# A change to a kernel

A Trainium2 kernel in raw Bass. Each change is traced through the code before it is run; then its result is given, and at the end why.

## The inputs

From the reference program:

~~~python
kernel_name = 'mk_prb_d2_jaxref_r8_92b0a2'
~~~

The reference program's inputs, by name, type and shape:

~~~text
L0_attn_x: float32 [1, 2048, 128]
L0_attn_norm_weight: float32 [128]
L0_attn_Wk: float32 [64, 128]
L0_attn_Wv: float32 [128, 128]
L0_attn_Wq: float32 [64, 128]
L0_attn_eta: float32 [64]
L0_attn_Wout: float32 [128, 128]
L0_ffn_w_gate: float32 [128, 16]
L0_ffn_w_noise: float32 [128, 16]
L0_ffn_W1: float32 [16, 128, 256]
L0_ffn_b1: float32 [16, 256]
L0_ffn_W2: float32 [16, 256, 128]
L0_ffn_b2: float32 [16, 128]
L1_attn_wq: float32 [1, 128, 128]
L1_attn_wk: float32 [1, 128, 128]
L1_attn_wv: float32 [1, 128, 128]
L1_attn_wo: float32 [128, 128]
L1_ffn_w1_w: float32 [512, 128]
L1_ffn_w1_s: float32 [512]
L1_ffn_w2_w: float32 [512, 128]
L1_ffn_w2_s: float32 [512]
L1_ffn_h1_w: float32 [512, 512]
L1_ffn_h1_s: float32 [512]
L1_ffn_h2_w: float32 [512, 512]
L1_ffn_h2_s: float32 [512]
L1_ffn_w3_w: float32 [128, 512]
L1_ffn_w3_s: float32 [128]
~~~

## The kernel

This version passes the check below. Parts that the changes do not touch are left out, as marked.

~~~python
from contextlib import ExitStack
import numpy as np
import concourse.bass as bass
from concourse import mybir
ALU = mybir.AluOpType
ACT = mybir.ActivationFunctionType
AX = mybir.AxisListType
F32 = mybir.dt.float32
I32 = mybir.dt.int32
F16 = mybir.dt.float16
P = 128
T, D = 2048, 128
NT = T // P
F = 64
HALF = 16
S = T // HALF
L = 2 * HALF
W = S - 1
SH = S // 2 + 1
N = float(F * D)
BANK = 512
EPS_LN, EPS_RMS, ETA_MIN = 1e-5, 1e-6, 1e-6
EXPERT = 1
EH = 256
HID = 512
TOLERANCE = 2.0 ** -12
HT4 = HID // P
ROT = 64
ZC = 256
LOW = 2.0 ** 11
LIMIT = 2.0 ** 15
C_ID, C_CAUSAL, C_ONES, C_END = 0, 128, 256, 384
RW = L + 2
R_N, R_0, R_CD, R_D, R_G, R_T, R_Q, R_B, R_R, R_E, R_X = range(L, L + 11)
R_Z = R_R + (R_R - R_D)
R_END = R_Z + 1
SCAN = R_X - R_N + 1
EO_STEP = 19
EH_LATE = 4
POOL_STEP = 8
def shape_constants():
    c = np.zeros((P, C_END), np.float32)
    i = np.arange(P)
    c[:, C_ID:C_ID + P] = np.eye(P)
    c[:, C_CAUSAL:C_CAUSAL + P] = np.where(i[None, :] > i[:, None], -1e30, 0.0)
    c[:, C_ONES:C_ONES + P] = 1.0
    return c
class Order:
    def __init__(self, engine, semaphore):
        self.engine, self.semaphore, self.n, self.offset = engine, semaphore, 0, 0
    def did(self, instruction):
        instruction.then_inc(self.semaphore, 1)
        self.n += 1
        return self.n
    def need(self, n):
        self.engine.wait_ge(self.semaphore, n + self.offset)
def program(nc, a, out):
    with ExitStack() as ctx:
        def sb(name, shape, dt=F32):
            return ctx.enter_context(nc.sbuf_tensor(name, shape, dt))
        def sem(name):
            return ctx.enter_context(nc.semaphore(name))
        x = sb("x", [P, NT, D])
        xn = sb("xn", [P, NT, D])
        xT = sb("xT", [P, T])
        con = sb("con", [P, C_END])
        ident = con[:, C_ID:C_ID + P]
        ones = con[:, C_ONES:C_ONES + P]
        wkT = sb("wkT", [P, F])
        wvT = sb("wvT", [P, D])
        wqT = sb("wqT", [P, F])
        woutT = sb("woutT", [P, D])
        normw = sb("normw", [P, 1])
        etac = sb("etac", [P, 1])
        w1e = sb("w1e", [P, EH])
        w2e = sb("w2e", [P, 2, D])
        b1e = sb("b1e", [P, 2])
        b2e = sb("b2e", [1, D])
        st = sb("st", [P, NT, 6])
        mv = sb("mv", [P, NT, 2])
        lnt = sb("lnt", [P, 7, NT])
        mxb = sb("mxb", [P, 40])
        rsums = sb("rsums", [P, 40])
        small = sb("small", [P, 40])
        arena = sb("arena", [P, 45000])
        at = [0]
        def take(n):
            at[0] += n
            return arena[:, at[0] - n:at[0]]
        wturn, wswap, wskip, wvT2, wo, WVO, s3 = (take(P) for _ in range(7))
        w1T, w2T, w3T = (take(HID) for _ in range(3))
        w3T = w3T.rearrange("p (m e) -> p m e", m=HT4)
        s1, s2, sh1, sh2, s1h, s12 = (take(HT4) for _ in range(6))
        a_tab = at[0]
        HT = take(2 * T).rearrange("p (h t) -> p h t", h=2)
        cosT, sinT = arena[:, a_tab:a_tab + T], arena[:, a_tab + T:a_tab + 2 * T]
        a_blocks = at[0]
        KU = take(SH * 2 * L).rearrange("p (c t i) -> p c t i", c=SH, t=2)
        UXf = take(SH * 2 * (HALF + 1))
        UX = UXf.rearrange("p (c h j) -> p c h j", c=SH, h=2)
        VT = take(T + HALF)
        VXf = take(S * (HALF + 1))
        VX = VXf.rearrange("p (s j) -> p s j", s=S)
        xrT = take(T)
        KE = take(SH * HALF)
        QT, QE = take(T // 2), xT[:, 0:T // 2]
        XR = arena[:, at[0]:at[0] + T].rearrange("p (n d) -> p n d", n=NT)
        Gf = take((HALF + 1) * S)
        G = Gf.rearrange("p (j s) -> p j s", j=HALF + 1)
        CC = take(6 * (L + 1) * L)[0:W].rearrange("p (q j t) -> p q j t", q=6, j=L + 1)
        GG = take(L * L)[0:W].rearrange("p (j t) -> p j t", j=L)
        VC = take(L * L)[0:W].rearrange("p (j l) -> p j l", j=L)
        tmpA, tmpB = (Gf[0:W, L * L * i:L * L * (i + 1)].rearrange("p (j t) -> p j t", j=L) for i in range(2))
        tmpC, tmpD = (xrT[0:W, L * L * i:L * L * (i + 1)].rearrange("p (j t) -> p j t", j=L) for i in range(2))
        tmpE, tmpF = (VXf[0:W, L * L * i:L * L * (i + 1)].rearrange("p (j t) -> p j t", j=L) for i in range(2))
        tmpK, tmpS = (q[0:W, 0:L * L].rearrange("p (j t) -> p j t", j=L) for q in (KE, UXf))
        STf = take(R_END * RW)[0:W]
        ST = STf.rearrange("p (r t) -> p r t", t=RW)
        lane = take(12 * L)[0:W].rearrange("p (r t) -> p r t", t=L)
        VB, MM, KD, FD, M2, MR, MZ, DVS, VJJ, SB, T0, T1 = range(12)
        SG = take(L * SCAN)[0:W].rearrange("p (j k) -> p j k", k=SCAN)
        WS = take(L * SCAN)[0:W].rearrange("p (j k) -> p j k", k=SCAN)
        HG = take((L + 1) * 3)[0:W].rearrange("p (j k) -> p j k", k=3)
        S3 = take(L * 3)[0:W].rearrange("p (j k) -> p j k", k=3)
        SQ = take(L)[0:W]
        U, P2 = take(L)[0:W], take(2 * L)[0:W].rearrange("p (r t) -> p r t", r=2)
        sc = take(16)
        rh, bound, agree = sc[0:W, 2:4], sc[0:W, 4:5], sc[0:W, 5:6]
        wcol, negm = sc[0:L, 6:7], sc[0:L, 7:8]
        wts, c0, c1 = take(L)[0:W], take(HALF)[0:W], take(L)[0:W]
        U32, UW, WM = (take(F)[0:L] for _ in range(3))
        VW, WSUM = (take(D)[0:L] for _ in range(2))
        MW = take(D)
        a_oj = at[0]
        OJf = take(sum(n * n for n in range(L - 1)))
        OJ, o_ = [], 0
        for j in range(L - 2):
            n_ = L - 2 - j
            OJ.append(OJf[0:W, o_:o_ + n_ * n_].rearrange("p (l t) -> p l t", l=n_))
            o_ += n_ * n_
        KF = OJf[0:F, 0:T]
        MS, MQ, DIAG = OJf[0:F, 2 * T:2 * T + D], OJf[0:F, 2 * T + D:2 * T + 2 * D], OJf[:, 2 * T + 2 * D:2 * T + 3 * D]
        MT = OJf[:, 2 * T + 3 * D:2 * T + 3 * D + F]
        g_ = OJf[:, 2 * T + 4 * D:2 * T + 4 * D + 16]
        vt, dv_, d2, sp_ = (g_[:, i:i + 1] for i in range(4))
        kt, su, rs, r2, mean, var, sd, rinv_ = (g_[0:F, i:i + 1] for i in range(4, 12))
        b_at = [a_blocks]
        def second(n):
            b_at[0] += n
            return arena[:, b_at[0] - n:b_at[0]]
        w1H, w1L, w2H, w2L = (second(HID // 2).bitcast(F16) for _ in range(4))
        w3H, w3L = (second(HID // 2).bitcast(F16).rearrange("p (m e) -> p m e", m=HT4) for _ in range(2))
        h1H, h1L, h2H, h2L = (second(HT4 * HID // 2).bitcast(F16).rearrange("p (k o) -> p k o", k=HT4) for _ in range(4))
        xH, xL = (second(T // 2).bitcast(F16) for _ in range(2))
        qT1, kT1 = second(T), second(T)
        V1 = second(T).rearrange("p (n e) -> p n e", n=NT)
        hAf, hBf = second(HT4 * T), second(HT4 * T)
        hAH, hAL, hBH, hBL = (h[:, i * HT4 * T // 2:(i + 1) * HT4 * T // 2].bitcast(F16).rearrange("p (m t) -> p m t", m=HT4)
                              for h in (hAf, hBf) for i in range(2))
        Pr = [second(T) for _ in range(2)]
        PT = [second(T), xn[:, :, :].rearrange("p n d -> p (n d)")]
        assert max(b_at[0], at[0]) <= 45000, (b_at, at)
        TURN = [hBf[:, T * c:T * c + 2 * BANK].rearrange("p (k t) -> p k t", k=2) for c in range(2)]
        xd = hBf[:, T + 2 * BANK:T + 3 * BANK]
        h1S, h2S = (hBf[:, c:c + HT4 * HID].rearrange("p (k o) -> p k o", k=HT4) for c in (2 * T, 0))
        WC = [hBf[:, T + HID * i:T + HID * (i + 1)] for i in range(4)]
        gate_ = [hBf[:, 3 * T + ZC * i:3 * T + ZC * (i + 1)] for i in range(8)]
        TH, ZA, ZG, zd = gate_[0:3], gate_[3:6] + [second(ZC) for _ in range(3)], gate_[6], gate_[7]
        NZ = len(ZA)
        FP, RP = ([q[:, BANK * i:BANK * (i + 1)] for i in range(4)] for q in (qT1, kT1))
        fin, ysc = V1, Pr[0]
        def weights_of(i):
            return (w1T, w2T, w3T.rearrange("p m e -> p (m e)"))[i] if i < 3 else (h1S, h2S)[(i - 3) // 4][:, (i - 3) % 4, :]
        h1G, h2G = (q.rearrange("p (k o) -> p k o", k=HT4) for q in (qT1, kT1))
        gA, gB, gC, gz = (hAf[:, T * i:T * (i + 1)].rearrange("p (m t) -> p m t", m=HT4) for i in range(4))
        gT = hBf[:, 0:T].rearrange("p (m t) -> p m t", m=HT4)
        s12a, tern, ends = small[:, 0:HT4], small[:, 4:15], small[:, 16:16 + 3 * HT4]
        sums, reach, tmax, top_, ends_ok, fits = small[:, 28:30], small[:, 30:32], small[:, 32:33], small[:, 33:34], small[:, 34:35], small[:, 35:36]
        low_scale = small[:, 36:37]
        mxs, nbs, rsum, rinv = (lnt[:, i, :] for i in range(2, 6))
        PS = ctx.enter_context(nc.psum_tensor("PS", [P, 8, BANK], F32))
        flag = sb("flag", [1, 1], I32)
        fits_flag = sb("fits_flag", [1, 1], I32)
        x_in = [sem(f"x_in{c}") for c in range(4)]
        early_in, eta_in, moe_in, late_in = sem("early_in"), sem("eta_in"), sem("moe_in"), sem("late_in")
        dve_order, act_order, pool_order, loop_order = (
            sem(n) for n in ("dve_order", "act_order", "pool_order", "loop_order"))
        var_ready, sd_ready = sem("var_ready"), sem("sd_ready")
        xr_ready, xn_ready, set_once = sem("xr_ready"), sem("xn_ready"), sem("set_once")
        xrt_done, xrt_act, xrt_dve = sem("xrt_done"), sem("xrt_act"), sem("xrt_dve")
        k_done, v_done, kphi_act, vt_ready, vx_ready = sem("k_done"), sem("v_done"), sem("kphi_act"), sem("vt_ready"), sem("vx_ready")
        eta_set, k_ready, ku_ready, ku_act = sem("eta_set"), sem("k_ready"), sem("ku_ready"), sem("ku_act")
        vgram_done, vgram_act, gram_done, gram_act, gram_dve, lanes_done, lanes_act = (
            sem(n) for n in ("vgram_done", "vgram_act", "gram_done", "gram_act", "gram_dve", "lanes_done", "lanes_act"))
        xnt_done, xnt_act, eh_done, eh_act, eo_done = (sem(n) for n in ("xnt_done", "xnt_act", "eh_done", "eh_act", "eo_done"))
        q_done, qphi_act, q_ready = sem("q_done"), sem("qphi_act"), sem("q_ready")
        last_done, last_act, mrow_ready, neg_done, neg_act = (sem(n) for n in ("last_done", "last_act", "mrow_ready", "neg_done", "neg_act"))
        vc_ready, oj_ready, b_ready, sb_ready, rows_set, outer_ready = (
            sem(n) for n in ("vc_ready", "oj_ready", "b_ready", "sb_ready", "rows_set", "outer_ready"))
        ssq_ready, sigma_ready, w_ready, h_ready = sem("ssq_ready"), sem("sigma_ready"), sem("w_ready"), sem("h_ready")
        wts_ready, wcol_done, uw_ready, mw_done, mw_act = (sem(n) for n in ("wts_ready", "wcol_done", "uw_ready", "mw_done", "mw_act"))
        c0_ready, shift_done, agree_ready, count_done, flag_set = (sem(n) for n in ("c0_ready", "shift_done", "agree_ready", "count_done", "flag_set"))
        c2_ready, sq_act, step_ready, t_ready = (sem(n) for n in ("c2_ready", "sq_act", "step_ready", "t_ready"))
        ao_done, x1_ready = sem("ao_done"), sem("x1_ready")
        token_ready, state_ready, pred_done, d2_ready, ss_done, s_ready = (
            sem(n) for n in ("token_ready", "state_ready", "pred_done", "d2_ready", "ss_done", "s_ready"))
        rows_ready, sum_done, sq_rows_ready, sq_done, var_s_ready, sd_s_ready = (
            sem(n) for n in ("rows_ready", "sum_done", "sq_rows_ready", "sq_done", "var_s_ready", "sd_s_ready"))
        gmt_done, gmt_act, gmw_done, gmw_act = (sem(n) for n in ("gmt_done", "gmt_act", "gmw_done", "gmw_act"))
        tab_in, small_in, h_in = sem("tab_in"), sem("small_in"), [sem(f"h_in{i}") for i in range(2)]
        var2_ready, sd2_ready, shift_ready, xn2_act, xn2_dve, xt2_done, xt2_act = (
            sem(n) for n in ("var2_ready", "sd2_ready", "shift_ready", "xn2_act", "xn2_dve", "xt2_done", "xt2_act"))
        wvo_done, wvo_act, turn_done, skip_done, skip_act, rope_dve, turned_dve, turned_pool = (
            sem(n) for n in ("wvo_done", "wvo_act", "turn_done", "skip_done", "skip_act", "rope_dve", "turned_dve", "turned_pool"))
        v1_done, v1_act = sem("v1_done"), sem("v1_act")
        s_done, bias_ready, p_ready, pt_done, pt_act, pv_done, pv_read = (
            sem(n) for n in ("s_done", "bias_ready", "p_ready", "pt_done", "pt_act", "pv_done", "pv_read"))
        z_done, tanh_ready, hA_ready = sem("z_done"), sem("tanh_ready"), sem("hA_ready")
        g1_done, g1_act, g2_done, g2_act, y_done, out_ready = (
            sem(n) for n in ("g1_done", "g1_act", "g2_done", "g2_act", "y_done", "out_ready"))
        scales_ready = sem("scales_ready")
        w16_ready, xh_act, xl_ready, gate_high, gate_low, wsq_act, wc_ready, tern_ready, rest_ready, low_ready = (
            sem(n) for n in ("w16_ready", "xh_act", "xl_ready", "gate_high", "gate_low", "wsq_act", "wc_ready", "tern_ready", "rest_ready", "low_ready"))
        sums_ready, sums_done, reach_ready, fits_ready, fits_done, fits_set = (sem(n) for n in ("sums_ready", "sums_done", "reach_ready", "fits_ready", "fits_done", "fits_set"))
        gw_in, gz_done, gt_ready, ga_ready, gh_done, gb_ready, gy_done, gy_read, net_order = (
            sem(n) for n in ("gw_in", "gz_done", "gt_ready", "ga_ready", "gh_done", "gb_ready", "gy_done", "gy_read", "net_order"))
        out_sem, out_again = sem("out_sem"), sem("out_again")
        def bank(b, rows=P, cols=BANK):
            return PS[0:rows, b, 0:cols]
        def groups_of(t):
            before = sum((u + 4) // 4 for u in range(t))
            return [(before + k, c, min(4, t + 1 - c)) for k, c in enumerate(range(0, t + 1, 4))]
        NU = HT4 * T // ZC
        counts = [2] * 16
        first = np.cumsum([0] + counts)
        banks = [(6, 3, 2)] * 8 + [(6, 3)] * 4 + [(6,)] * 4
        GATE_EARLY = [range(first[t], first[t] + min(counts[t], len(banks[t]))) for t in range(NT)] + [()]
        GATE_LATE = [range(GATE_EARLY[t].stop, first[t + 1]) for t in range(NT)] + [()]
        GATE_BANK = [banks[t][k % len(banks[t])] for t in range(NT) for k in range(counts[t])]
        GATE_AFTER = [max([w for w in range(u) if GATE_BANK[w] == GATE_BANK[u]], default=None) for u in range(NU)]
        assert len(GATE_BANK) == NU
        V_RUNS = [(b, s0, min(26, S - s0)) for b, s0 in zip((7, 2, 3, 5, 6), range(0, S, 26))]
        KU_RUNS = [(b, c0, min(15, SH - c0)) for b, c0 in zip((4, 7, 0, 1, 2), range(0, SH, 15))]
        K2 = BANK // HALF
        BLOCKS = [(slice(0, HALF), slice(0, L)), (slice(HALF, L), slice(HALF, L))]
        LANE_RUNS = [(0, 5, 0), (5, 5, 0), (10, 5, 0), (15, 2, 0), (17, 5, 1), (22, 5, 1), (27, 5, 1), (32, 1, 1)]
# ... lines 247 to 278 left out
        def general_path(engine, run):
            engine.wait_ge(flag_set, 1)
            agreed = engine.value_load(flag[0:1, 0:1], min_val=0, max_val=1)
            with engine.If(agreed == 0):
                run()
        def network_general_path(engine, run):
            engine.wait_ge(fits_set, 1)
            fit = engine.value_load(fits_flag[0:1, 0:1], min_val=0, max_val=1)
            with engine.If(fit == 0):
                run()
# ... lines 289 to 318 left out
            def values_gram(r):
                b, s0, cnt = V_RUNS[r]
                pe.wait_ge(vt_ready, min((s0 + cnt) * HALF // BANK, 3) + 1)
                pe.wait_ge(vx_ready, (s0 + cnt - 1) * HALF // BANK + 1)
                if r >= 1:
                    pe.wait_ge(vt_ready, 4)
                if r >= 3:
                    pe.wait_ge(k_ready, 2)
                for s in range(s0, s0 + cnt):
                    i = mm(PS[0:L, b, (s - s0) * (HALF + 1):(s - s0 + 1) * (HALF + 1)], VT[:, HALF * s:HALF * s + L], VX[:, s, :], start=True, stop=True)
                i.then_inc(vgram_done, 1)
# ... lines 330 to 425 left out
            def normed(c):
                b = 4 * ((c + 1) % 2)
                pe.wait_ge(xn2_act, 2 * c + 2)
                pe.wait_ge(xn2_dve, 2 * c + 2)
                if c >= 2:
                    pe.wait_ge(xt2_act, c - 1)
                for n in range(4 * c, 4 * c + 4):
                    i = tr(PS[:, b, (n % 4) * P:(n % 4 + 1) * P], xn[:, n, :], ident)
                i.then_inc(xt2_done, 1)
            def projected(c):
                b = 4 * ((c + 1) % 2)
                xc = xT[:, c * BANK:(c + 1) * BANK]
                pe.wait_ge(xt2_act, c + 1)
                if c >= 2:
                    pe.wait_ge(rope_dve, 2 * c - 2)
                    pe.wait_ge(skip_act, 2 * c - 2)
                mm(bank(b + 2), wturn, xc, start=True, stop=True).then_inc(turn_done, 1)
                mm(bank(b + 3), wswap, xc, start=True, stop=True).then_inc(turn_done, 1)
                mm(bank(b + 1), wskip, xc, start=True, stop=True).then_inc(skip_done, 1)
            def values(c):
                b = (4, 0, 5, 1)[c]
                pe.wait_ge(*((xt2_act, c + 3) if c < 2 else (skip_act, 2 * c + 2)))
                for n in range(4 * c, 4 * c + 4):
                    i = mm(PS[:, b, (n % 4) * P:(n % 4 + 1) * P], xT[:, n * P:(n + 1) * P], WVO, start=True, stop=True)
                i.then_inc(v1_done, 1)
# ... lines 451 to 489 left out
            def turn_round(t, gi, c, cnt):
                pe.wait_ge(p_ready, gi + 1)
                if gi >= 2:
                    pe.wait_ge(pt_act, gi - 1)
                for b in range(c, c + cnt):
                    i = tr(PS[:, 4 + gi % 2, (b - c) * P:(b - c + 1) * P], Pr[t % 2][:, b * P:(b + 1) * P], ident)
                i.then_inc(pt_done, 1)
            def weighted(t, gi, c, cnt):
                pe.wait_ge(pt_act, gi + 1)
                if c == 0:
                    (pe.wait_ge(pv_read, t) if t else pe.wait_ge(reach_ready, 2))
                for b in range(c, c + cnt):
                    i = mm(PS[:, 7, (t % 4) * D:(t % 4 + 1) * D], PT[t % 2][:, b * P:(b + 1) * P], V1[:, b, :], start=(b == 0), stop=(b == t))
                if c + cnt > t:
                    i.then_inc(pv_done, 1)
# ... lines 505 to 577 left out
        def _(act):
# ... lines 579 to 607 left out
            def values_gram(r):
                b, s0, cnt = V_RUNS[r]
                act.wait_ge(vgram_done, r + 1)
                f(G[2 * L:3 * L, :, s0:s0 + cnt].rearrange("p j s -> p s j"), PS[0:L, b, 0:cnt * (HALF + 1)].rearrange("p (s j) -> p s j", s=cnt),
                  ACT.Copy).then_inc(vgram_act, 1)
            def keys_gram(r):
                b, c0, cnt = KU_RUNS[r]
                act.wait_ge(gram_done, r + 1)
                for h in range(2):
                    first, end = max(c0, h), min(c0 + cnt, SH - 1 + h)
                    i = f(G[0:2 * L, :, first + h * (S - SH):end + h * (S - SH)].rearrange("p j s -> p s j"),
                          PS[0:2 * L, b, 0:cnt * 2 * (HALF + 1)].rearrange("p (c h j) -> p c h j", c=cnt, h=2)[:, first - c0:end - c0, h, :], ACT.Copy)
                i.then_inc(gram_act, 1)
# ... lines 621 to 652 left out
            def hidden(h, ch):
                act.wait_ge(eh_done, 4 * h + ch + 1)
                f(HT[:, h, ch * BANK:(ch + 1) * BANK], bank((4, 0)[h] + ch), ACT.Relu, bias=b1e[:, h:h + 1]).then_inc(eh_act, 1)
            act.wait_ge(moe_in, 64)
            for h in range(2):
                for ch in range(4):
                    if (h, ch) == (0, 0):
                        act.wait_ge(c2_ready, 2)
                        for js, ts in BLOCKS:
                            f(tmpB[:, js, ts], CC[:, 5, 1:L + 1, :][:, js, ts], ACT.Square).then_inc(sq_act, 1)
                    if 4 * h + ch < 8 - EH_LATE:
                        hidden(h, ch)
            act.wait_ge(set_once, 15)
            for j in range(L):
# ... lines 667 to 671 left out
                if j < L - 1:
                    w = WS[:, j, SCAN - 1:SCAN]
                    f(ST[:, R_E, j + 1:j + 2], w, ACT.Copy, scale=1.0 + EPS_LN)
                    f(ST[:, R_X, j + 2:j + 3], w, ACT.Copy, scale=-EPS_LN)
                if j < EH_LATE:
                    hidden(1, 4 - EH_LATE + j)
            act.wait_ge(wvo_done, 1)
            f(WVO, PS[:, 7, 0:D], ACT.Copy).then_inc(wvo_act, 1)
# ... lines 680 to 682 left out
            def general():
                with act.Fori(0, T) as t:
                    act.wait_ge(ss_done, t + 1)
                    f(sp_, PS[:, 6, 0:1], ACT.Sqrt).then_inc(s_ready, 1)
                    act.wait_ge(var_s_ready, t + 1)
                    f(sd, var, ACT.Sqrt).then_inc(sd_s_ready, 1)
                act.wait_ge(gmt_done, 1)
                f(MT, PS[:, 4, 0:F], ACT.Copy).then_inc(gmt_act, 1)
                act.wait_ge(gmw_done, 1)
                for h0 in (0, F):
                    f(MW[h0:h0 + F, :], PS[0:F, 7, 0:D], ACT.Copy).then_inc(gmw_act, 1)
            general_path(act, general)
            def deviations(h):
                half = slice(8 * h, 8 * h + 8)
                act.wait_ge(var2_ready, h + 1)
                f(lnt[:, 1, half], lnt[:, 0, half], ACT.Sqrt).then_inc(sd2_ready, 1)
            def normed(c):
                for n in range(4 * c, 4 * c + 2):
                    f(xn[:, n, :], x[:, n, :], ACT.Identity, scale=lnt[:, 1, n:n + 1], bias=lnt[:, 6, n:n + 1]).then_inc(xn2_act, 1)
            def transposed(c):
                act.wait_ge(xt2_done, c + 1)
                f(xT[:, c * BANK:(c + 1) * BANK], bank(4 * ((c + 1) % 2)), ACT.Copy).then_inc(xt2_act, 1)
            def high(c):
                f(xH[:, c * BANK:(c + 1) * BANK], xT[:, c * BANK:(c + 1) * BANK], ACT.Copy).then_inc(xh_act, 1)
# ... lines 707 to 730 left out
            def tanh(u):
                act.wait_ge(z_done, u + 1)
                if u == 0:
                    act.wait_ge(scales_ready, 2)
                if u >= 3:
                    act.wait_ge(hA_ready, u - 2)
                f(TH[u % 3], PS[:, GATE_BANK[u], 0:ZC], ACT.Tanh, scale=s1h[:, u % HT4:u % HT4 + 1]).then_inc(tanh_ready, 1)
# ... lines 738 to 754 left out
            def turned_back(t):
                for gi, c, cnt in groups_of(t):
                    act.wait_ge(pt_done, gi + 1)
                    f(PT[t % 2][:, c * P:(c + cnt) * P], PS[:, 4 + gi % 2, 0:cnt * P], ACT.Copy).then_inc(pt_act, 1)
                    yield
# ... lines 760 to 792 left out
            def network():
                with act.Fori(0, 4) as c:
                    for m in range(HT4):
                        act.wait_ge(gz_done, c * HT4 + m + 1)
                        f(gT[:, m, :], bank(m), ACT.Tanh, scale=s1h[:, m:m + 1]).then_inc(gt_ready, 1)
                    for i, (b0, dst, s_) in enumerate(((0, gB, sh1), (4, gC, sh2))):
                        for m in range(HT4):
                            act.wait_ge(gh_done, c * 2 * HT4 + i * HT4 + m + 1)
                            f(dst[:, m, :], bank(b0 + m), ACT.Gelu, scale=s_[:, m:m + 1]).then_inc(gb_ready, 1)
# ... lines 802 to 824 left out
            def outer(dst, a_, b_):
                for js, ts in BLOCKS:
                    sh = [W, js.stop - js.start, ts.stop - ts.start]
                    tt(dst[:, js, ts], a_[:, js].unsqueeze(2).broadcast_to(sh), b_[:, ts].unsqueeze(1).broadcast_to(sh), ALU.mult).then_inc(outer_ready, 1)
            def product(dst, a_, b_):
                for js, ts in BLOCKS:
                    tt(dst[:, js, ts], a_[:, js, ts], b_[:, js, ts], ALU.mult).then_inc(outer_ready, 1)
# ... lines 832 to 852 left out
            def low_part(low, value, high, rest, cols):
                o.need(o.did(tt(rest, value, high, ALU.subtract)))
                return tt(low, rest, low_scale.broadcast_to([P, cols]), ALU.mult)
# ... lines 856 to 869 left out
            def gate_parts(u):
                m, c = u % HT4, u // HT4
                cols = slice(c * ZC, (c + 1) * ZC)
                pool.wait_ge(gate_high, u + 1)
                if u:
                    pool.wait_ge(gate_low, u)
                low_part(hAL[:, m, cols], ZA[u % NZ], hAH[:, m, cols], zd, ZC).then_inc(gate_low, 1)
            def weights(i):
                pool.wait_ge(wsq_act, i + 1)
                o.need(o.did(tt(WC[i % 4], WC[i % 4], weights_of(i), ALU.mult)))
                tt(WC[i % 4], WC[i % 4], weights_of(i), ALU.subtract).then_inc(wc_ready, 1)
# ... lines 881 to 885 left out
            def network():
                pool.wait_ge(y_done, 4)
                pool.dma_start(h1G, a["h1_T"]).then_inc(gw_in, 16)
                pool.dma_start(h2G, a["h2_T"]).then_inc(gw_in, 16)
                pool.wait_ge(gy_read, 4)
                pool.wait_ge(out_sem, 64)
                pool.dma_start(out_dram, fin).then_inc(out_again, 16)
                pool.wait_ge(out_again, 16)
            network_general_path(pool, network)
        @block.vector
        def _(dve):
# ... lines 897 to 899 left out
            R = [lane[:, i, :] for i in range(12)]
            def last():
                need(o.n)
            def statistics(h):
                for n in range(8 * h, 8 * h + 8):
                    if n % 4 == 0:
                        dve.wait_ge(x_in[n // 4], 16)
                    did(v.bn_stats(st[:, n, :], x[:, n, :]))
                last()
                for n in range(8 * h, 8 * h + 8):
                    did(v.bn_aggr(mv[:, n, :], st[:, n, :]))
                last()
                did(v.tensor_scalar(lnt[:, 0, 8 * h:8 * h + 8], mv[:, 8 * h:8 * h + 8, 1], EPS_LN, None, ALU.add))
                v.tensor_scalar(lnt[:, 1, 8 * h:8 * h + 8], mv[:, 8 * h:8 * h + 8, 1], 1.0 + EPS_RMS, EPS_RMS * EPS_LN, ALU.mult, ALU.add).then_inc(var_ready, 1)
            def rms_normed(h):
                dve.wait_ge(sd_ready, h + 1)
                did(v.reciprocal(lnt[:, 0:2, 8 * h:8 * h + 8], lnt[:, 0:2, 8 * h:8 * h + 8]))
                last()
                for n in range(8 * h, 8 * h + 8):
                    v.tensor_scalar(XR[:, n, :], x[:, n, :], mv[:, n, 0:1], lnt[:, 1, n:n + 1], ALU.subtract, ALU.mult).then_inc(xr_ready, 1)
# ... lines 920 to 937 left out
            def values(ch):
                dve.wait_ge(v_done, ch + 1)
                v.tensor_copy(VT[:, ch * BANK:(ch + 1) * BANK], bank(ch)).then_inc(vt_ready, 1)
            def keys(h):
                c0, c1, d0 = ((0, K2, 0), (K2, SH, K2 - 1))[h]
                z = PS[:, 4:7, :].rearrange("p b c -> p (b c)")[:, c0 * HALF:c1 * HALF].rearrange("p (c i) -> p c i", i=HALF)
                dve.wait_ge(kphi_act, h + 1)
                v.scalar_tensor_tensor(out=KU[:, c0:c1, 0, 0:HALF], in0=z, scalar=0.0, in1=KE[:, c0 * HALF:c1 * HALF].rearrange("p (c i) -> p c i", i=HALF),
                                       op0=ALU.max, op1=ALU.add).then_inc(k_ready, 1)
                dve.wait_ge(k_ready, h + 1)
                v.tensor_copy(KU[:, d0:c1 - 1, 0, HALF:L], KU[:, d0 + 1:c1, 0, 0:HALF]).then_inc(ku_ready, 1)
                for hf in range(2):
                    h0 = slice(F * hf, F * hf + F)
                    v.tensor_scalar(UX[h0, c0:c1, hf, 0:HALF], KU[h0, c0:c1, 0, 0:HALF], etac[h0, 0:1], None, ALU.mult).then_inc(ku_ready, 1)
# ... lines 952 to 970 left out
            def diagonal(m, first=0, right=0):
                return m.rearrange("p j t -> p (j t)")[:, first * (L + 1) + right:L * L - right * L:L + 1]
            def rows_of(r, js, ts):
                return R[r][:, js].unsqueeze(2).broadcast_to([W, js.stop - js.start, ts.stop - ts.start])
            def columns_of(r, js, ts):
                return r[:, ts].unsqueeze(1).broadcast_to([W, js.stop - js.start, ts.stop - ts.start])
# ... lines 977 to 1144 left out
            def first_block(b):
                xb = x[:, 4 * b:4 * b + 4, :].rearrange("p n d -> p (n d)")
                dve.wait_ge(ao_done, b + 1)
                v.tensor_tensor(xb, xb, bank(b), ALU.add).then_inc(x1_ready, 1)
            def statistics(b):
                dve.wait_ge(x1_ready, b + 1)
                for n in range(4 * b, 4 * b + 4):
                    did(v.bn_stats(st[:, n, :], x[:, n, :]))
            def variances(h):
                need(o.n)
                for n in range(8 * h, 8 * h + 8):
                    did(v.bn_aggr(mv[:, n, :], st[:, n, :]))
                need(o.n)
                v.tensor_scalar(lnt[:, 0, 8 * h:8 * h + 8], mv[:, 8 * h:8 * h + 8, 1], EPS_LN, None, ALU.add).then_inc(var2_ready, 1)
            def shifts(h):
                half = slice(8 * h, 8 * h + 8)
                dve.wait_ge(sd2_ready, h + 1)
                need(did(v.reciprocal(lnt[:, 1, half], lnt[:, 1, half])))
                v.scalar_tensor_tensor(out=lnt[:, 6, half], in0=mv[:, half, 0], scalar=-1.0, in1=lnt[:, 1, half], op0=ALU.mult, op1=ALU.mult).then_inc(shift_ready, 1)
            def normed(c):
                for n in range(4 * c + 2, 4 * c + 4):
                    v.tensor_scalar(xn[:, n, :], x[:, n, :], mv[:, n, 0:1], lnt[:, 1, n:n + 1], ALU.subtract, ALU.mult).then_inc(xn2_dve, 1)
# ... lines 1167 to 1201 left out
            def gate(u):
                m, c = u % HT4, u // HT4
                dve.wait_ge(tanh_ready, u + 1)
                if u:
                    dve.wait_ge(hA_ready, u)
                if u >= NZ:
                    dve.wait_ge(gate_low, u - NZ + 1)
                need(did(v.scalar_tensor_tensor(out=ZG, in0=TH[u % 3], scalar=1.0, in1=PS[:, GATE_BANK[u], 0:ZC], op0=ALU.add, op1=ALU.mult)))
                v.scalar_tensor_tensor(out=ZA[u % NZ], in0=PS[:, GATE_BANK[u], ZC:2 * ZC], scalar=s12[:, m:m + 1], in1=ZG,
                                       op0=ALU.mult, op1=ALU.mult).then_inc(hA_ready, 1)
                dve.wait_ge(hA_ready, u + 1)
                v.tensor_copy(hAH[:, m, c * ZC:(c + 1) * ZC], ZA[u % NZ]).then_inc(gate_high, 1)
# ... lines 1214 to 1295 left out
INPUTS = ["L0_attn_x", "L0_attn_norm_weight", "L0_attn_eta", "L0_ffn_W1", "L0_ffn_W2", "L0_ffn_b2", "L1_attn_wo", "L1_ffn_w3_s"]
TRANSPOSED = {"WkT": "L0_attn_Wk", "WvT": "L0_attn_Wv", "WqT": "L0_attn_Wq", "WoutT": "L0_attn_Wout", "w1_T": "L1_ffn_w1_w", "w2_T": "L1_ffn_w2_w"}
BY_PARTITION = {"s1": "L1_ffn_w1_s", "s2": "L1_ffn_w2_s", "sh1": "L1_ffn_h1_s", "sh2": "L1_ffn_h2_s"}
def rotary_tables():
    freqs = np.power(np.float32(10000.0), -np.arange(ROT // 2, dtype=np.float32) / np.float32(ROT // 2))
    angle = (np.arange(T, dtype=np.float32)[None, :] * freqs[:, None]).astype(np.float32)
    cos, sin = np.cos(angle).astype(np.float32), np.sin(angle).astype(np.float32)
    return np.concatenate([cos] * 4), np.concatenate([-sin, sin] * 2)
def kernel(**inputs):
# ... lines 1305 to 1321 left out
    aps = {n: nc.dram_tensor(n, v.shape, mybir.dt.from_np(v.dtype), kind="ExternalInput").ap() for n, v in arrays.items()}
    out = nc.dram_tensor("out", (1, T, D), F32, kind="ExternalOutput").ap()
# ... lines 1324 to 1326 left out
~~~

## The check

Each version is built for the chip and then run in the instruction-level simulator with its race detector on. The run must end, and the outputs must be finite and agree with the reference within bounds. A version can fail by a data race, a semaphore race, a deadlock, NaN or inf, wrong values, a read of memory that it has not written, or a refusal by the build. The simulator fills memory that was never written with NaN and refuses most reads of bytes that still belong to an earlier tile.

## Change 1, to the kernel above

~~~diff
--- before.py
+++ after.py
@@ -36,7 +36,7 @@
 R_END = R_Z + 1
 SCAN = R_X - R_N + 1
 EO_STEP = 19
-EH_LATE = 4
+EH_LATE = 5
 POOL_STEP = 8
 def shape_constants():
     c = np.zeros((P, C_END), np.float32)
~~~

### Trace

1. The diff has one hunk: `EH_LATE = 4` becomes `EH_LATE = 5`. In the printed code the constant is read in three places, all on ScalarE: the guard `if 4 * h + ch < 8 - EH_LATE`, the guard `if j < EH_LATE`, and the argument in `hidden(1, 4 - EH_LATE + j)`. Touched are `HT`, `b1e`, the PSUM banks of `hidden`, and the semaphores `eh_done` and `eh_act`.

2. Early loop. The nest runs h = 0, 1 and ch = 0 to 3, so the flat index 4h + ch runs 0 to 7. With 4 the guard was `< 4`, giving (0,0), (0,1), (0,2), (0,3). With 5 it is `< 3`, giving (0,0), (0,1), (0,2). Tile (0,3) leaves the early part.

3. Late loop. `for j in range(L)` has L = 32. With 4 the calls were `hidden(1, j)` for j = 0 to 3. With 5 they are `hidden(1, j - 1)` for j = 0 to 4: ch = -1, 0, 1, 2, 3. The total stays 3 + 5 = 8 calls, so the number of `eh_act` increments is unchanged.

4. Does the moved call still mean tile (0,3)? The flat index 4·1 + (-1) = 3 matches, but `hidden` does not use only the flat index. Each of its expressions needs evaluation at h = 1, ch = -1.

5. The wait: `act.wait_ge(eh_done, 4 * h + ch + 1)` is 4 - 1 + 1 = 4, the same value as for (0,3). Nothing is wrong with this count.

6. The destination: `HT[:, h, ch * BANK:(ch + 1) * BANK]` becomes `HT[:, 1, -512:0]`. The time axis has T = 2048 elements. Under NumPy-like slicing the start resolves to 1536 and the stop to 0, so the range holds no elements; it does not wrap to the end of row 0. Its shape would be [128, 0], or the slice itself would be rejected as out of range.

7. The source: `bank((4, 0)[h] + ch)` is `bank(0 - 1)`, that is `PS[0:P, -1, 0:512]`. If a negative index wraps, this is bank 7, which is what (0,3) used through 4 + 3. If it does not wrap, it lies outside the tensor's 8 banks. In the wrapped case the source has 512 elements per partition against none in the destination. One ACTIVATE cannot take 512 input elements to an empty output.

8. The bias: `b1e[:, h:h + 1]` is `b1e[:, 1:2]`, where tile (0,3) needs `b1e[:, 0:1]`. So even if offsets were computed without any check, landing at 2048 - 512 = 1536 of the flat `HT` row, which is the place of tile (0,3), the bias column would be that of the other half. That path could give wrong values where the two columns differ.

9. Could the call be skipped at run time or guarded? The loop over j is a Python `range`, unrolled when the program is made. At j = 0 both `j < L - 1` and `j < EH_LATE` hold, and `hidden(1, -1)` is traced unconditionally. The bad access pattern is therefore formed during construction, before simulation starts.

10. Suppose an empty output were accepted. Then `HT[:, 0, 1536:2048]` would have no printed writer, while `eh_act` would still count to 8. A consumer of that part of `HT` would meet bytes never written, NaN in the simulator. The PE consumer of `HT` is in left-out lines, so its exact wait is not visible.

11. The rest of the late calls: j = 1 gives `hidden(1, 0)` with wait 5, `HT[:, 1, 0:512]`, bank 0; j = 4 gives `hidden(1, 3)` with wait 8, `HT[:, 1, 1536:2048]`, bank 3. These have valid shapes and the right bias, each one scan step later than before. Whether that delay upsets the PE order around banks 0 to 3 and 7 depends on left-out lines and cannot be settled here, and it would come after the construction fault.

12. Space does not change; no buffer depends on `EH_LATE`. No new semaphore is made.

13. Weighing: the first fault met is the slice `-512:0` beside a 512-wide source, certain on every schedule because it arises while instructions are being built. Behind it stand an unwritten quarter of `HT` (if empty outputs pass) and a wrong bias (if negative offsets pass raw). The forecast is that the build refuses the kernel.

Verdict before the run: the build refuses it (chance of passing: 3 in 100).

### Result

The version was refused by the build.

~~~text
IndexError: index -1 for dimension 1 is out of range [0, 8) for [128, 8, 512]. Note bass does not support negative indexing.
  line 577, in program: @block.scalar
  line 677, in _: hidden(1, 4 - EH_LATE + j)
  line 655, in hidden: f(HT[:, h, ch * BANK:(ch + 1) * BANK], bank((4, 0)[h] + ch), ACT.Relu, bias=b1e[:, h:h + 1]).then_inc(eh_act, 1)
  line 229, in bank: return PS[0:rows, b, 0:cols]
~~~

## Trying a fix

Step 7's out-of-range case is the fault: at j = 0, line 677 asks for `hidden(1, -1)`, so line 229 indexes `PS` dimension 1 with -1, outside [0, 8). Step 13's slice was not what raised. The late call must carry flat index 3 into h = 0, ch = 3.

~~~diff
--- before.py
+++ after.py
@@ -675,5 +675,5 @@
                     f(ST[:, R_X, j + 2:j + 3], w, ACT.Copy, scale=-EPS_LN)
                 if j < EH_LATE:
-                    hidden(1, 4 - EH_LATE + j)
+                    hidden(*divmod(8 - EH_LATE + j, 4))
             act.wait_ge(wvo_done, 1)
             f(WVO, PS[:, 7, 0:D], ACT.Copy).then_inc(wvo_act, 1)
~~~

The flat index 8 - EH_LATE + j runs from 3 to 7, so the late tiles are (0,3), then (1,0) to (1,3). Bank, destination, bias and wait count follow, and `eh_act` still totals 8 in the same order. The remaining risk is a left-out TensorE wait that needs the fourth `eh_act` before the scan can reach its first late tile, which would deadlock. Each tile moves by one scan step only, so a pass is likely. Chance of passing: 85 in 100.

The patched version passed the check.

The run confirms that the late loop may issue (0,3) and then (1,0) to (1,3) without a deadlock or a race; the patched version was not run on a chip. The patch cures the fault for the check, keeps five late tiles and gives up nothing of the change. The forecast's "Each tile moves by one scan step only" is false: (0,3) moves from the early loop to j = 0, (1,0) to (1,3) move one step, and (0,0) to (0,2) stay.

## Why change 1 failed

The deciding rule is that raw Bass does not accept a negative index, as the message itself states, and a Python `range` loop meets it while instructions are being made. With `EH_LATE = 4` the late calls were `hidden(1, j)`, from ch = 0 upwards, so the fixed h = 1 was right for each of them; that protected the line before the change.

On a chip. The build refuses this version, so no program exists and nothing reaches a chip.

The trace in hindsight. The trace's cause is right: step 3 decided it by listing the negative ch, and step 7 named the bank index outside the 8 banks. Step 7's doubt whether that index wraps to bank 7 is settled: it does not.

Step 13 is false where it says "the first fault met is the slice `-512:0`". Python evaluates the `HT` argument before `bank(...)`, and the traceback ends in `bank`, so the slice raised nothing. Step 6's alternative that the slice would be rejected therefore did not occur. Whether it yields an empty range (step 6) or a raw offset (step 8) is not shown, because the build stopped before anything used it.

Step 13 also calls the unwritten part "an unwritten quarter of `HT`", which is false: `HT[:, 0, 1536:2048]` is 512 of 2 x 2048 elements per partition, an eighth of `HT`.

Step 11's doubt about the PE order is settled for the check: the patched version issues (1,0) to (1,3) at the same late steps j = 1 to 4 and passed.

To carry over. When a constant moves work between a loop over (h, ch) and a loop with h fixed, evaluate the fixed loop's index at its first trip. With h fixed at 1, `4 - EH_LATE + j` must stay at or above 0, so `EH_LATE` may not exceed 4 unless h is derived from the flat index too. A flat index that still matches does not by itself give the right bank, slice or bias.
